# Decoder layer: S5 mixing, cross-attention and a feed-forward with expanded weights

A Trainium2 kernel in raw Bass, and a series of changes to it. Each change is traced through the code, then its result is given.

The kernel writes one instruction stream per engine inside an `nc.Block()` and orders the streams with named semaphores. The S5 phase walks `NG` groups: the sync queue loads `xa`, the vector and pool engines compute normalisation statistics, the scalar engine applies them, and the tensor engine forms `split3` products that are added back into `xa`. In the same loop the scalar, vector and pool engines combine chunks of `xu` and `yd`; a fold phase then turns these into the weights stored in `wu_d` and `wd_d`. Attention runs in `attn_loop` over PSUM slots counted by `pe_slot`, `act_hi` and `dve_slot`, and the feed-forward follows with `STEPS` bank steps per group. DRAM scratch tensors carry keys, values, weights and activations between phases, and SBUF bytes pass from one phase's buffers to the next behind semaphore waits.

## The inputs

The reference program's inputs, by name, type and shape:

~~~text
x: float32 [4, 2048, 512]
ctx_1024: float32 [4, 77, 512]
L0_attn_log_dt: float32 [64]
L0_attn_log_Lambda_real: float32 [64]
L0_attn_Lambda_imag: float32 [64]
L0_attn_V: complex64 [64, 64]
L0_attn_Vinv: complex64 [64, 64]
L0_xattn_Wq: float32 [512, 512]
L0_xattn_Wk: float32 [512, 512]
L0_xattn_Wv: float32 [512, 512]
L0_xattn_Wo: float32 [512, 512]
L0_ffn_W_exp: float32 [512, 2048]
L0_ffn_b_exp: float32 [2048]
L0_ffn_up_weights: float32 [11, 1024, 2, 2]
L0_ffn_up_bias: float32 [2048]
L0_ffn_down_weights: float32 [11, 1024, 2, 2]
L0_ffn_W_con: float32 [2048, 512]
L0_ffn_b_con: float32 [512]
L0_ffn_down_bias: float32 [512]
~~~

## The kernel

This version passes the check below. Parts that the changes do not touch are left out, as marked.

~~~python
import concourse.bass as bass
from concourse import mybir
from contextlib import ExitStack
import math
def decoder_layer(nc, x, ctxT, log_dt, log_re, lam_im, vt, vinv, wqT, wkT, wvT, woT, wexpT, bexp, upbias,
                  lo_up, lo_dn, hi_up, hi_dn, wcon, bcon, dbias, ident_in, out):
    F32, F32R, I32 = mybir.dt.float32, mybir.dt.float32r, mybir.dt.int32
    ALU = mybir.AluOpType
    ACT = mybir.ActivationFunctionType
    AX = mybir.AxisListType
    P = 128
    NB, S, D = x.shape
    HS = vt.shape[0]
    L = ctxT.shape[2] // x.shape[0]
    HID = wexpT.shape[0]
    NH = 16
    HD = D // NH
    KC = D // P
    HPC = P // HD
    CK = HPC * L
    KP = (CK + 2) // 3
    CKP = 3 * KP
    NJ = KC * 3
    V_AT = [0, 2 * HD, 5 * HD, 9 * HD]
    MC = HID // P
    LOS = 7
    HIS = 4
    LOW = lo_up.shape[1]
    GT = 512
    FOLD = 16
    T = GT // P
    NG = NB * S // GT
    GB = S // GT
    XW = D + 1
    XP = D + 2
    EPS = 1e-5
    SCALE = 1.0 / math.sqrt(HD)
    MAGIC = 1.5 * 2.0 ** 23
    C1, C2 = 6.28125, 0.001934051513671875
    C3 = 2 * math.pi - C1 - C2
    PI_CLAMP = 3.1415925
    LN2_HI, LN2_LO = 0.693145751953125, 1.428606765330187e-06
    EXP_SERIES = [1.0 / math.factorial(k) for k in range(7, 0, -1)]
    EXP_MAX = 87.0
    x_g = x.rearrange("t (g p) d -> g p t d", p=P)
    x1_d = nc.dram_tensor("x1_scratch", [NB * S, D], F32).ap()
    x2_d = nc.dram_tensor("x2_scratch", [NB * S, D], F32).ap()
# ... lines 48 to 51 left out
    kt_d = nc.dram_tensor("kt_scratch", [2, P, KC, NB * L], F32).ap()
    v_d = nc.dram_tensor("v_scratch", [2, L, NB, D], F32).ap()
    wu_d = nc.dram_tensor("wu_scratch", [MC, P, D], F32).ap()
    wd_d = nc.dram_tensor("wd_scratch", [MC, P, D], F32).ap()
# ... lines 56 to 59 left out
        def __init__(self, at):
            self.at = at
        def put(self, name, shape, dt):
            size = 4 * math.prod(shape[1:])
            t = nc.alloc_sbuf_tensor_at(name, shape, dt, offset=self.at)
            self.at += -(-size // 32) * 32
            return t
# ... lines 67 to 187 left out
    tup = wgu[:, lo_at[LOS - 1]:lo_at[LOS]]
    tdn = wgd[:, lo_at[LOS - 1]:lo_at[LOS]]
    with ExitStack() as ctx:
        def sem(name):
            return ctx.enter_context(nc.semaphore(name))
        ps = ctx.enter_context(nc.psum_tensor("ps", [P, 8, 512], F32))
        s5_loaded, ident_loaded, kctx_loaded, wv_loaded = (
            sem(n) for n in ("s5_loaded", "ident_loaded", "kctx_loaded", "wv_loaded"))
        lo_loaded = [sem("lo_up_loaded"), sem("lo_dn_loaded")]
        xu_loaded = [sem(f"xu_loaded{q}") for q in range(4)]
        bias_loaded, hiw_loaded, yd_loaded = sem("bias_loaded"), sem("hiw_loaded"), sem("yd_loaded")
        s5_act, s5_dve, s5_pe = sem("s5_act"), sem("s5_dve"), sem("s5_pe")
        r_zero, r_hi, r_lo = sem("r_zero"), sem("r_hi"), sem("r_lo")
        kv_pe, kv_hi, kv_lo = sem("kv_pe"), sem("kv_hi"), sem("kv_lo")
        kv_stored = sem("kv_stored")
        lo_step, tup_ready, tdn_ready = sem("lo_step"), sem("tup_ready"), sem("tdn_ready")
        xu_pe, bup_pe, bup_back = sem("xu_pe"), sem("bup_pe"), sem("bup_back")
        xu_back = [sem("xu_back_act"), sem("xu_back_dve")]
        x_loaded, x1_stored = sem("x_loaded"), sem("x1_stored")
        ln_step, ln_var, ln_pow, ln_ready = sem("ln_step"), sem("ln_var"), sem("ln_pow"), sem("ln_ready")
        half_ready, xn1_ready = sem("half_ready"), sem("xn1_ready")
        t1_done, hi1_done, lo1_done = sem("t1_done"), sem("hi1_done"), sem("lo1_done")
        s5_done, x1_ready = sem("s5_done"), sem("x1_ready")
        up_mul, up_add = sem("up_mul"), sem("up_add")
        dn_q, dn_p, dn_a, dn_b = sem("dn_q"), sem("dn_p"), sem("dn_a"), sem("dn_b")
        fold_pe = sem("fold_pe")
        fold_out = [sem("fold_out_act"), sem("fold_out_dve")]
        fold_stored = [sem(f"fold_stored{i}") for i in range(4)]
        upb_ready = sem("upb_ready")
        x1_loaded, x2_stored = sem("x1_loaded"), sem("x2_stored")
        wq_loaded, wq_hi, wq_lo = sem("wq_loaded"), sem("wq_hi"), sem("wq_lo")
        wo_loaded, wo_hi, wo_lo = sem("wo_loaded"), sem("wo_hi"), sem("wo_lo")
        k_zero, v_zero, k_loaded, v_loaded = sem("k_zero"), sem("v_zero"), sem("k_loaded"), sem("v_loaded")
        xn2_ready = sem("xn2_ready")
        pre_pe, pre_hi, pre_lo = sem("pre_pe"), sem("pre_hi"), sem("pre_lo")
# ... lines 223 to 232 left out
        LN_STEPS = 4
        P_SLOT = {2: 0, 3: 4, 0: 14, 1: 21}
        O_SLOT = {2: 3, 3: 7, 0: 18, 1: 20}
        X_SLOT = (9, 11, 17, 19)
        V_SLOT = (8, 10, 12, 13)
        Q_SLOT = 24
        SLOT_GROUP = [-1] * 3 + [-2] + [-1] * 3 + [-2] + [-1, 1, -1, 1, -1, -1] + [0] * 3 + [1, -1, 1, -1] + [0] * 3 + [1] * 4
        SLOTS, HI_SLOTS = 28, 24
        hi_slot = lambda n: n - sum(o < n for o in O_SLOT.values())
        STEPS = MC + KC
        def after(eng, s, n):
            if not (isinstance(n, int) and n == 0):
                eng.wait_ge(s, n)
        class Link:
            def __init__(self, eng, s, n=0):
                self.eng, self.s, self.n = eng, s, n
            def __call__(self, ins, meanwhile=None):
                self.n = self.n + 1
                ins.then_inc(self.s, 1)
                if meanwhile:
                    meanwhile()
                self.eng.wait_ge(self.s, self.n)
        class Slots:
            def __init__(self, s, per):
                self.s, self.per, self.last = s, per, per - 1
            def start(self):
                self.last -= self.per
            def done(self, ins, n):
                ins.then_inc(self.s, n - self.last)
                self.last = n
        def attn_loop(eng, body):
            inside = lambda g: lambda d: 0 <= g + d < NG
            for g in (0, 1):
                body(g, inside(g))
            with eng.Fori(2, NG - 2) as g:
                body(g, lambda d: True)
            for g in range(NG - 2, NG + 2):
                body(g, inside(g))
# ... lines 271 to 278 left out
        assert [(h, c) for h, _, _, c, _ in pieces] == [(0, 0), (1, 0), (1, 1), (2, 1), (2, 2), (3, 2)]
        def split3(pe, bank, parts, first=True, last=True):
            n = 3 * len(parts)
            i = 0
            for ah, al, bh, bl in parts:
                for a, b in ((ah, bh), (ah, bl), (al, bh)):
                    mm = pe.matmul(bank, a, b, start=first and i == 0, stop=last and i == n - 1)
                    i += 1
            return mm
        def pair(m, i, d):
            if m == 0:
                return 4 * i + 2 * d, 4 * i + 2 * d + 1, 2 * i + d
            if m == 1:
                return 4 * i + d, 4 * i + d + 2, 2 * i + d
            if m == 2:
                return i + 8 * d, i + 8 * d + 4, i + 4 * d
            return i + 4 * d, i + 4 * d + 8, i + 4 * d
# ... lines 296 to 304 left out
        def stored(sp, s, g):
            sp.wait_ge(s, (g + 1) * 16)
        block = ctx.enter_context(nc.Block())
        @block.sync
        def _(sp):
# ... lines 310 to 315 left out
            sp.dma_start(wv[:, :, :], rows(wvT)).then_inc(wv_loaded, 16)
            sp.dma_start(wgu[:, :], lo_up).then_inc(lo_loaded[0], 16)
            wexp_v = wexpT.rearrange("(c p) n -> p c n", p=P)
            for q in range(4):
                sp.dma_start(xu[:, 4 * q:4 * q + 4, 0:D], wexp_v[:, 4 * q:4 * q + 4, :]).then_inc(xu_loaded[q], 16)
                if q == 0:
                    sp.dma_start(xa[:, 0, :, :], x_g[0]).then_inc(x_loaded, 16)
            sp.dma_start(be[:, :], bexp).then_inc(bias_loaded, 16)
            sp.dma_start(ub[:, :], upbias).then_inc(bias_loaded, 16)
            sp.dma_start(ident[:, :], ident_in).then_inc(ident_loaded, 16)
            sp.dma_start(hiw[:, 0, :, :, :], hi_up).then_inc(hiw_loaded, 16)
            sp.dma_start(hiw[:, 1, :, :, :], hi_dn).then_inc(hiw_loaded, 16)
            sp.dma_start(yd[:, :, :], wcon.rearrange("(c p) n -> p c n", p=P)).then_inc(yd_loaded, 16)
            sp.dma_start(wgd[:, :], lo_dn).then_inc(lo_loaded[1], 16)
            sp.wait_ge(kv_lo, KC + NB)
            sp.dma_start(kt_d[0], raw(kth[:, :, :])).then_inc(kv_stored, 16)
            sp.dma_start(kt_d[1], raw(ktl[:, :, :])).then_inc(kv_stored, 16)
            sp.dma_start(v_d[0], raw(vsh[:, :, :])).then_inc(kv_stored, 16)
            sp.dma_start(v_d[1], raw(vsl[:, :, :])).then_inc(kv_stored, 16)
            sp.wait_ge(kv_stored, 64)
            for g in range(1, 4):
                sp.wait_ge(x_loaded, 16 * g)
                sp.dma_start(xa[:, g, :, :], x_g[g]).then_inc(x_loaded, 16)
            def s5_store(g):
                sp.wait_ge(x1_ready, KC * g + KC)
                sp.dma_start(x1_st[g], xa[:, g % 4, :, :]).then_inc(x1_stored, 16)
                stored(sp, x1_stored, g)
            with sp.Fori(0, NG - 4) as g:
                s5_store(g)
                sp.wait_ge(x_loaded, (g + 4) * 16)
                sp.dma_start(xa[:, g % 4, :, :], x_g[g + 4]).then_inc(x_loaded, 16)
            for g in range(NG - 4, NG):
                s5_store(g)
                n = g - (NG - 4)
                if n < 2:
                    after(sp, x1_loaded, n * 16)
                    sp.dma_start(x1[:, n, :, :], x1_ld[n]).then_inc(x1_loaded, 16)
            sp.dma_start(wq_raw[:, :, :], rows(wqT)).then_inc(wq_loaded, 16)
            def store_fold(half, d):
                for j in range(4):
                    for out in fold_out:
                        sp.wait_ge(out, 8 * half + 2 * j + 2)
                    four = slice(4 * j, 4 * j + 4)
                    sp.dma_start(d[four].rearrange("m p n -> p m n"), fold[:, four, :]).then_inc(fold_stored[j], 16)
            def load_k(b):
                for hl, t in ((0, kh), (1, kl)):
                    for h in range(HPC):
                        sp.dma_start(raw(t[h * HD:(h + 1) * HD, b % 2, :, h * L:(h + 1) * L]),
                                     kt_d[hl, h * HD:(h + 1) * HD, :, b * L:(b + 1) * L]).then_inc(k_loaded, 16)
            def load_v(b):
                for hl, t in ((0, vh), (1, vl)):
                    for h, r, n, c, at in pieces:
                        to = V_AT[c] + h * HD
                        src = v_d[hl, r:r + n, b, :].rearrange("k (f n) -> k f n", f=KC)
                        sp.dma_start(raw(t[at:at + n, :, to:to + HD]),
                                     src[:, :, h * HD:(h + 1) * HD]).then_inc(v_loaded, 16)
            def load_x1(g):
                sp.wait_ge(x1_loaded, g * 16)
                sp.dma_start(x1[:, g % 4, :, :], x1_ld[g]).then_inc(x1_loaded, 16)
            store_fold(0, wu_d)
            load_x1(2)
            sp.wait_ge(k_zero, 1)
            load_k(0)
            store_fold(1, wd_d)
            sp.wait_ge(v_zero, 1)
            load_v(0)
            sp.dma_start(wo_raw[:, :, :], rows(woT)).then_inc(wo_loaded, 16)
            sp.wait_ge(k_loaded, 16 * 2 * HPC)
            load_k(1)
            load_x1(3)
            def store_x2(g):
                sp.wait_ge(dve_slot, SLOTS * g + O_SLOT[3] + 1)
                sp.dma_start(x2_g[g - 2], x1[:, (g + 2) % 4, :, :]).then_inc(x2_stored, 16)
                sp.wait_ge(x2_stored, (g - 1) * 16)
            def turn(g):
                sp.wait_ge(x1_loaded, g * 16 + 32)
                store_x2(g)
                sp.dma_start(x1[:, (g + 2) % 4, :, :], x1_ld[g + 2]).then_inc(x1_loaded, 16)
            for b in range(NB):
                g = GB * b
# ... lines 396 to 400 left out
                if b < NB - 1:
                    sp.wait_ge(s_done, T * g)
                    load_k(b + 1)
                sp.wait_ge(pe_slot, SLOTS * g + V_SLOT[-1] + 1)
                load_v(b)
# ... lines 406 to 412 left out
            def load_w(ms):
                for m in ms:
                    for t, d in ((wu_raw, wu_d), (wd_raw, wd_d)):
                        sp.dma_start(t[m][:, :], d[m]).then_inc(w_loaded[m], 16)
# ... lines 417 to 433 left out
            def store_out(g):
                sp.wait_ge(out_ready, T * g + T)
                sp.dma_start(out_g[g], x2[:, g % 2, :, :]).then_inc(out_stored, 16)
                stored(sp, out_stored, g)
# ... lines 438 to 444 left out
        def _(pool):
            nc.gpsimd.memset(rh[:, :, :].bitcast(F32), 0.0)
            nc.gpsimd.memset(rl[:, :, :].bitcast(F32), 0.0).then_inc(r_zero, 1)
            link = Link(pool, lo_step)
            def paths(w, up, loaded, ready, stages=range(1, LOS)):
                pool.wait_ge(loaded, 16)
                for s in stages:
                    n = 2 ** s
# ... lines 453 to 456 left out
                    else:
                        new = new.rearrange("p (h o) -> p h o", o=2)
                        old = old.unsqueeze(2).broadcast_to([P, MC * n, 2])
                    ins = nc.gpsimd.tensor_tensor(new, new, old, ALU.mult)
                    if s < LOS - 1:
                        link(ins)
                    else:
                        ins.then_inc(ready, 1)
            paths(wgu, True, lo_loaded[0], tup_ready)
            nc.gpsimd.memset(mhalf[:, :], -0.5).then_inc(half_ready, 1)
            def rsqrt(n, read, count):
                after(pool, read, count)
                pool.wait_ge(half_ready, 1)
                pool.wait_ge(ln_var, n + 1)
                nc.gpsimd.tensor_tensor(rstd[:, :], var_e[:, :], mhalf[:, :], ALU.pow).then_inc(ln_pow, 1)
                pool.wait_ge(ln_pow, n + 1)
                nc.gpsimd.tensor_tensor(nmr[:, :], nmean[:, :], rstd[:, :], ALU.mult).then_inc(ln_ready, 1)
            rsqrt(0, xn1_ready, 0)
            rsqrt(1, xn1_ready, T)
            pool.wait_ge(yd_loaded, 16)
            def body(g, m, i, _more, ahead):
                md = HIS - 1 - m
                after(pool, dn_b, 2 * g)
                after(pool, dn_a, 2 * g)
                pool.wait_ge(hiw_loaded, 32)
                for d in range(2):
                    ca, cb, q = pair(md, i, d)
                    nc.gpsimd.tensor_tensor(td[:, d, 1, :], yd[:, cb, :],
                                            hiw[:, 1, md, q, 2:3].broadcast_to([P, D]), ALU.mult).then_inc(dn_p, 1)
                pool.wait_ge(dn_p, 2 * g + 2)
                pool.wait_ge(dn_q, 2 * g + 2)
                if ahead:
                    rsqrt(g + 2, xn1_ready, T * (g + 2))
                for d in range(2):
                    ca, cb, q = pair(md, i, d)
                    nc.gpsimd.tensor_tensor(yd[:, ca, :], td[:, d, 0, :], td[:, d, 1, :], ALU.add).then_inc(dn_a, 1)
                for d in range(2):
                    ca, cb, q = pair(m, i, d)
                    for o, c in ((0, ca), (1, cb)):
                        pool.wait_ge(up_mul, 8 * g + 4 * d + 4)
                        pool.wait_ge(bup_back, 1)
                        nc.gpsimd.tensor_tensor(xu[:, c, 0:XW], tu[:, d, 2 * o, 0:XW], tu[:, d, 2 * o + 1, 0:XW],
                                                ALU.add).then_inc(up_add, 1)
            def down_paths(m):
                if m:
                    stages = {1: range(1, LOS - 2), 2: [LOS - 2], 3: [LOS - 1]}[m]
                    paths(wgd, False, lo_loaded[1], tdn_ready, stages)
            s5_loop(pool, body, down_paths)
            rsqrt(NG, xn1_ready, T * NG)
            pool.wait_ge(fold_pe, MC)
            pool.wait_ge(upb_ready, 1)
            nc.gpsimd.memset(kh[:, :, :, :].bitcast(F32), 0.0)
            nc.gpsimd.memset(kl[:, :, :, :].bitcast(F32), 0.0).then_inc(k_zero, 1)
            pool.wait_ge(fold_pe, 2 * MC)
            nc.gpsimd.memset(vh[:, :, :].bitcast(F32), 0.0)
            nc.gpsimd.memset(vl[:, :, :].bitcast(F32), 0.0)
            for e in es:
                z = nc.gpsimd.memset(e[:, :, CK:CKP], 0.0)
            z.then_inc(v_zero, 1)
            pool.wait_ge(v_zero, 1)
            def norm(g, has):
                if not has(0):
                    return
                if has(1):
                    rsqrt(NG + 1 + g, xn2_ready, g + 1)
                for t in range(T):
                    pool.wait_ge(rinv_ready, T * g + t + 1)
                    e = es[t % 2][:, :, 0:CK].rearrange("p f (h k) -> p f h k", k=L)
                    r = rinv[:, t % 2, :].rearrange("p (f h) -> p f h", f=KC)
                    for f in range(KC):
                        mul = nc.gpsimd.tensor_tensor(e[:, f], e[:, f], r[:, f].unsqueeze(2).broadcast_to([P, HPC, L]), ALU.mult)
                    mul.then_inc(p_ready, 1)
            attn_loop(pool, norm)
            rsqrt(2 * NG, xn2_ready, NG)
            pool.wait_ge(ob_loaded, 32)
            nc.gpsimd.tensor_tensor(ob[:, :], ob[:, :], ob2[:, :], ALU.add).then_inc(ob_ready, 1)
            pool.wait_ge(ob_ready, 1)
            def bias(g, more):
                pool.wait_ge(xn3_ready, g + 1)
                for t in range(T):
                    add = nc.gpsimd.tensor_tensor(x2[:, g % 2, t, :], x2[:, g % 2, t, :], ob[:, :], ALU.add)
                add.then_inc(x2b_ready, 1)
                if more:
                    rsqrt(2 * NG + 1 + g, xn3_ready, g + 1)
# ... lines 541 to 544 left out
        def _(act):
            A = nc.scalar.activation
# ... lines 547 to 549 left out
            A(col(14), col(12), ACT.Sin, scale=0.5).then_inc(s5_act, 1)
            def apply_tile(xs, xn, t):
                return A(xn[:, t, :], xs[:, t, :], ACT.Identity, bias=nmr[:, t:t + 1], scale=rstd[:, t:t + 1])
            def apply(xs, xn, ready):
                for t in range(T):
                    ins = apply_tile(xs, xn, t)
                ins.then_inc(ready, 1)
            def apply1(g):
                act.wait_ge(ln_ready, g + 1)
                after(act, t1_done, KC * g)
                for t in range(T):
                    apply_tile(xa[:, g % 4], xn1, t).then_inc(xn1_ready, 1)
            def hi1(g):
                for c in range(KC):
                    act.wait_ge(t1_done, KC * g + c + 1)
                    A(xt1h[:, g % 2, c, :], ps[:, c, :], ACT.Copy).then_inc(hi1_done, 1)
            for f in range(KC):
                act.wait_ge(kv_pe, f + 1)
                A(kth[:, f, :], ps[:, 4 + f, 0:NB * L], ACT.Copy).then_inc(kv_hi, 1)
            act.wait_ge(r_zero, 1)
            for k in range(NB):
                act.wait_ge(s5_pe, k + 1)
                if k < NB - 1:
                    act.wait_ge(s5_dve, 4 + k)
                for h in range(2):
                    half = slice(h * HS, (h + 1) * HS)
                    hi = A(rh[half, k, half], ps[half, k, 0:HS], ACT.Copy, scale=2.0)
                hi.then_inc(r_hi, 1)
                if k == NB - 1:
                    apply1(0)
                act.wait_ge(kv_pe, KC + k + 1)
                A(vsh[:, k, :], ps[0:L, 4 + k, :], ACT.Copy).then_inc(kv_hi, 1)
            for c in range(0, MC, 2):
                act.wait_ge(xu_pe, c + 1)
                A(xu[:, c, 0:D], ps[:, 4 + c % 4, :], ACT.Copy).then_inc(xu_back[0], 1)
            hi1(0)
            apply1(1)
            act.wait_ge(kv_stored, 64)
            act.wait_ge(hiw_loaded, 32)
            act.wait_ge(xu_back[1], MC // 2)
            act.wait_ge(bup_back, 1)
            def body(g, m, i, more, ahead):
                if more:
                    after(act, s5_done, KC * g)
                    hi1(g + 1)
                for d in range(2):
                    after(act, up_add, 4 * g)
                    ca, cb, q = pair(m, i, d)
                    for o in range(2):
                        A(tu[:, d, 2 * o, 0:XW], xu[:, ca, 0:XW], ACT.Copy, scale=hiw[:, 0, m, q, 2 * o:2 * o + 1]).then_inc(up_mul, 1)
                        A(tu[:, d, 2 * o + 1, 0:XW], xu[:, cb, 0:XW], ACT.Copy, scale=hiw[:, 0, m, q, 2 * o + 1:2 * o + 2]).then_inc(up_mul, 1)
                if ahead:
                    apply1(g + 2)
            s5_loop(act, body)
            act.wait_ge(up_add, 4 * NG)
            act.wait_ge(dn_a, 2 * NG)
            act.wait_ge(dn_b, 2 * NG)
            def fold_piece(n):
                act.wait_ge(fold_pe, n + 1)
                if n >= FOLD:
                    act.wait_ge(fold_stored[n % FOLD // 4], 16)
                A(fold[:, n % FOLD, :], ps[:, n % 8, :], ACT.Copy).then_inc(fold_out[0], 1)
            def apply2(g):
                act.wait_ge(ln_ready, NG + g + 1)
                apply(x1[:, g % 4], xn2, xn2_ready)
# ... lines 615 to 618 left out
            for c in range(KC):
                act.wait_ge(pre_pe, c + 1)
                A(xt2h[:, c, :], ps[:, 4 + c, :], ACT.Copy).then_inc(pre_hi, 1)
            act.wait_ge(wq_loaded, 16)
            A(wqh[:, :, :], wq_raw[:, :, :], ACT.Copy).then_inc(wq_hi, 1)
            for n in range(MC, 2 * MC, 2):
                fold_piece(n)
            for c in range(KC):
                act.wait_ge(pre_pe, KC + c + 1)
                A(qh[:, c, :], ps[:, 4 + c, :], ACT.Copy).then_inc(pre_hi, 1)
            for j in range(4):
                act.wait_ge(fold_stored[j], 16 * 2)
            def apply3(g):
                act.wait_ge(ln_ready, 2 * NG + g + 1)
                apply(x2[:, g % 2], xn3, xn3_ready)
            def split_w(m):
                act.wait_ge(w_loaded[m], 32)
                A(wuh[m][:, :], wu_raw[m][:, :], ACT.Copy).then_inc(w_hi, 1)
                A(wdh[m][:, :], wd_raw[m][:, :], ACT.Copy).then_inc(w_hi, 1)
            his = Slots(act_hi, HI_SLOTS)
            def attn_act(g, has):
                his.start()
                if isinstance(g, int) and g == NG + 1:
                    for c in range(KC):
                        act.wait_ge(pre3_pe, c + 1)
                        A(xt3h[:, 0, c, :], ps[:, c, :], ACT.Copy).then_inc(pre3_hi, 1)
                    split_w(2)
                    split_w(3)
                def hi(out, n):
                    act.wait_ge(pe_slot, SLOTS * g + n + 1)
                    bank = ps[:, 4 + n % 4, :]
                    if len(out.shape) == 3:
                        bank = bank[0:KP].rearrange("p (j n) -> p j n", j=4)
                    his.done(A(out, bank, ACT.Copy), hi_slot(n))
                def hi_p(t, d):
                    if has(d):
                        for q in range(3):
                            hi(pth[:, 4 * q:4 * q + 4, t * P:(t + 1) * P], P_SLOT[t] + q)
                def hi_x(c):
                    if has(1):
                        hi(xt2h[:, c, :], X_SLOT[c])
                def hi_v(f):
                    if has(-1):
                        hi(aoh[:, f, :], V_SLOT[f])
                def hi_q(o):
                    if has(1):
                        hi(qh[:, o, :], Q_SLOT + o)
                def exp(t):
                    if has(0):
                        act.wait_ge(e_ready, T * g + t + 1)
                        e = es[t % 2][:, :, 0:CK]
                        A(e, e, ACT.Exp, scale=SCALE).then_inc(exp_done, 1)
# ... lines 671 to 694 left out
                if isinstance(g, int) and g == 0:
                    act.wait_ge(wo_loaded, 16)
                    A(woh[:, :, :], wo_raw[:, :, :], ACT.Copy).then_inc(wo_hi, 1)
            attn_loop(act, attn_act)
            act.wait_ge(x2_stored, 16 * (NG - 2))
            def up_hi(g, k, n_gelu, m):
                bank = ps[:, 4 + (k + 2) % 4, :]
                act.wait_ge(pe_step, STEPS * g + k + 3)
                A(bank, bank, ACT.Gelu, bias=up_b[:, m:m + 1]).then_inc(act_gelu, 1)
                act.wait_ge(act_gelu, MC * g + n_gelu + 3)
                A(gth[:, m % 4, :], bank, ACT.Copy).then_inc(act_step, 1)
            up_hi(0, -2, -2, 0)
            up_hi(0, -1, -1, 1)
            def ffn_act(g, last):
                k = 0
                for m in range(MC):
# ... lines 711 to 714 left out
                    if m == 8 and not last:
                        for c in range(KC):
                            act.wait_ge(pe_step, STEPS * g + k + 3)
                            A(xt3h[:, (g + 1) % 2, c, :], ps[:, 4 + (k + 2) % 4, :], ACT.Copy).then_inc(act_step, 1)
                            k += 1
                    if last and m >= MC - 2:
# ... lines 721 to 728 left out
        def _(dve):
            V = nc.vector
# ... lines 731 to 773 left out
            def spread(xs, tiles):
                for t in tiles:
                    ins = V.bn_stats(st[:, t, :], xs[:, t, :])
                return ins
# ... lines 778 to 790 left out
            def stats(n, xs, *others):
                spread(xs, range(T)).then_inc(ln_step, 1)
                moments(n, *others)
            def stats1(g, *others):
                dve.wait_ge(x_loaded, 16 * g + 16)
                stats(g, xa[:, g % 4], *others)
            sub = lambda o, a, b: V.tensor_tensor(o, a, b.bitcast(F32), ALU.subtract)
            for f in range(KC):
                dve.wait_ge(kv_hi, f + 1)
                sub(ktl[:, f, :], ps[:, 4 + f, 0:NB * L], kth[:, f, :]).then_inc(kv_lo, 1)
            for k in range(NB):
                dve.wait_ge(s5_pe, k + 1)
# ... lines 803 to 805 left out
                dve.wait_ge(kv_hi, KC + k + 1)
                sub(vsl[:, k, :], ps[0:L, 4 + k, :], vsh[:, k, :]).then_inc(kv_lo, 1)
                if k == 1:
                    stats1(0)
# ... lines 810 to 816 left out
            def lo1(g):
                for c in range(KC):
                    dve.wait_ge(hi1_done, KC * g + c + 1)
                    sub(xt1l[:, g % 2, c, :], ps[:, c, :], xt1h[:, g % 2, c, :]).then_inc(lo1_done, 1)
            for c in range(1, MC, 2):
                dve.wait_ge(xu_pe, c + 1)
                V.tensor_copy(xu[:, c, 0:D], ps[:, 4 + c % 4, :]).then_inc(xu_back[1], 1)
            stats1(1)
            dve.wait_ge(bup_pe, 1)
            V.tensor_copy(xu[:, :, D], ps[:, 4, 0:MC]).then_inc(bup_back, 1)
            lo1(0)
            dve.wait_ge(hiw_loaded, 32)
            dve.wait_ge(yd_loaded, 16)
            def body(g, m, i, more, ahead):
                md = HIS - 1 - m
                def product(d, r):
                    ca, cb, q = pair(md, i, d)
                    mul = V.tensor_scalar(td[:, d, 2 * r, :], yd[:, ca, :], hiw[:, 1, md, q, r:r + 1], None, ALU.mult)
                    if r == 1:
                        mul.then_inc(dn_q, 1)
                products = [lambda d=d, r=r: product(d, r) for d in range(2) for r in range(2)]
                after(dve, dn_a, 2 * g)
                after(dve, dn_b, 2 * g)
                if ahead:
                    stats1(g + 2, products)
                else:
                    for p in products:
                        p()
                for d in range(2):
                    ca, cb, q = pair(md, i, d)
                    dve.wait_ge(dn_p, 2 * g + d + 1)
                    dve.wait_ge(dn_q, 2 * g + d + 1)
                    V.scalar_tensor_tensor(yd[:, cb, :], yd[:, cb, :], hiw[:, 1, md, q, 3:4], td[:, d, 2, :],
                                           ALU.mult, ALU.add).then_inc(dn_b, 1)
                if more:
                    lo1(g + 1)
                for c in range(KC):
                    dve.wait_ge(s5_done, KC * g + c + 1)
                    xs = xa[:, g % 4, :, c * P:(c + 1) * P]
                    V.tensor_tensor(xs, xs, ps[:, 4 + c, :].rearrange("p (t n) -> p t n", t=T), ALU.add).then_inc(x1_ready, 1)
            s5_loop(dve, body)
            dve.wait_ge(up_add, 4 * NG)
            V.tensor_tensor(up_b[:, :], xu[:, :, D], ub[:, :], ALU.add).then_inc(upb_ready, 1)
            dve.wait_ge(dn_a, 2 * NG)
            def fold_piece(n):
                dve.wait_ge(fold_pe, n + 1)
                if n >= FOLD:
                    dve.wait_ge(fold_stored[n % FOLD // 4], 16)
                V.tensor_copy(fold[:, n % FOLD, :], ps[:, n % 8, :]).then_inc(fold_out[1], 1)
            def spread2(g, tiles):
                if tiles[0] == 0:
                    dve.wait_ge(x1_loaded, 16 * g + 16)
                ins = spread(x1[:, g % 4], tiles)
                if tiles[-1] == T - 1:
                    ins.then_inc(ln_step, 1)
            def moments2(g):
                moments(NG + g)
# ... lines 874 to 890 left out
            def stats3(g):
                dve.wait_ge(x2_loaded, 16 * g + 16)
                stats(2 * NG + g, x2[:, g % 2])
            def split_w(m):
                for i, (hi, lo, whole) in enumerate(((wuh, wul, wu_raw), (wdh, wdl, wd_raw))):
                    dve.wait_ge(w_hi, 2 * m + i + 1)
                    sub(lo[m][:, :], whole[m][:, :], hi[m][:, :]).then_inc(w_lo, 1)
# ... lines 898 to 900 left out
                def lo(out, hi, n):
                    dve.wait_ge(act_hi, HI_SLOTS * g + hi_slot(n) + 1)
                    bank = ps[:, 4 + n % 4, :]
                    if len(out.shape) == 3:
                        bank = bank[0:KP].rearrange("p (j n) -> p j n", j=4)
                    los.done(sub(out, bank, hi), n)
                def lo_p(t, d):
                    if has(d):
                        for q in range(3):
                            part = lambda w: w[:, 4 * q:4 * q + 4, t * P:(t + 1) * P]
                            lo(part(ptl), part(pth), P_SLOT[t] + q)
                def lo_x(c):
                    if has(1):
                        lo(xt2l[:, c, :], xt2h[:, c, :], X_SLOT[c])
                def lo_v(f):
                    if has(-1):
                        lo(aol[:, f, :], aoh[:, f, :], V_SLOT[f])
                def lo_q(o):
                    if has(1):
                        lo(ql[:, o, :], qh[:, o, :], Q_SLOT + o)
                def residual(t, d):
                    if has(d):
                        dve.wait_ge(pe_slot, SLOTS * g + O_SLOT[t] + 1)
                        xs = x1[:, (g + d + 4) % 4, t, :]
                        los.done(V.tensor_tensor(xs, xs, ps[:, 4 + O_SLOT[t] % 4, :], ALU.add), O_SLOT[t])
# ... lines 926 to 995 left out
            def up_lo(g, k, m):
                dve.wait_ge(act_step, STEPS * g + k + 3)
                sub(gtl[:, m % 4, :], ps[:, 4 + (k + 2) % 4, :], gth[:, m % 4, :]).then_inc(dve_step, 1)
# ... lines 999 to 1027 left out
        def _(pe):
            def two(bank, a, b, c, d):
                pe.matmul(bank, a, b, start=True, stop=False)
                return pe.matmul(bank, c, d, start=False, stop=True)
            pe.wait_ge(kctx_loaded, 32)
            for f in range(KC):
                for k in range(KC):
                    mm = pe.matmul(ps[:, 4 + f, 0:NB * L], wk[:, k, f * P:(f + 1) * P], cT[:, k, :], start=(k == 0), stop=(k == KC - 1))
                mm.then_inc(kv_pe, 1)
            flat = lambda w: w[:, :, :].rearrange("q a p -> q (a p)")
            pe.wait_ge(s5_dve, 2)
            U = (flat(ur2), flat(ui2), flat(un2))
            pe.wait_ge(wv_loaded, 16)
            for k in range(NB):
# ... lines 1042 to 1045 left out
                else:
# ... lines 1047 to 1049 left out
                    if k < NB - 1:
                        two(ps[0:HS, k, 128:256], avr[:, :], wr, avn[:, :], wi)
                        mm = two(ps[0:HS, k, 256:384], avr[:, :], wi, avi[:, :], wr)
                mm.then_inc(s5_pe, 1)
                pe.wait_ge(kv_lo, k + 1)
                for c in range(KC):
                    mm = pe.matmul(ps[0:L, 4 + k, :], cT[:, c, k * L:(k + 1) * L], wv[:, c, :], start=(c == 0), stop=(c == KC - 1))
                mm.then_inc(kv_pe, 1)
            pe.wait_ge(tup_ready, 1)
            for c in range(MC):
                if c % 4 == 0:
                    pe.wait_ge(xu_loaded[c // 4], 16)
                if c < 4:
                    pe.wait_ge(kv_lo, KC + c + 1)
                else:
                    pe.wait_ge(xu_back[c % 2], (c - 4) // 2 + 1)
                pe.matmul(ps[:, 4 + c % 4, :], tup[:, c * P:(c + 1) * P], xu[:, c, 0:D], start=True, stop=True).then_inc(xu_pe, 1)
            pe.wait_ge(bias_loaded, 32)
            pe.wait_ge(xu_back[0], (MC - 4) // 2 + 1)
            for c in range(MC):
                mm = pe.matmul(ps[:, 4, c:c + 1], tup[:, c * P:(c + 1) * P], be[:, c:c + 1], start=True, stop=True)
            mm.then_inc(bup_pe, 1)
            pe.wait_ge(ident_loaded, 16)
            def t1(g):
                for t in range(T):
                    pe.wait_ge(xn1_ready, T * g + t + 1)
                    for c in range(KC):
# ... lines 1077 to 1079 left out
                        if t == T - 1:
                            mm.then_inc(t1_done, 1)
            pe.wait_ge(r_lo, NB)
            t1(0)
# ... lines 1084 to 1086 left out
            def body(g, s, more):
                if more:
                    t1(g + 1)
                after(pe, x1_ready, KC * g)
                for c in range(KC):
                    pe.wait_ge(lo1_done, KC * g + c + 1)
                    for j in range(NB):
                        sl = slice(j * P, (j + 1) * P)
                        r_h = rh[:, 0:NB - j, :].rearrange("p k n -> p (k n)")
                        r_l = rl[:, 0:NB - j, :].rearrange("p k n -> p (k n)")
                        mm = split3(pe, ps[:, 4 + c, j * P:NB * P], [(xt1h[:, s, c, sl], xt1l[:, s, c, sl], r_h, r_l)],
                                    first=(j == 0), last=(j == NB - 1))
                    mm.then_inc(s5_done, 1)
            body(0, 0, True)
            body(1, 1, True)
            with pe.Fori(1, NG // 2 - 1) as h:
                body(2 * h, 0, True)
                body(2 * h + 1, 1, True)
            body(NG - 2, 0, True)
            body(NG - 1, 1, False)
            pe.wait_ge(up_add, 4 * NG)
            pe.wait_ge(x1_ready, KC * NG)
            def turn2(bank, c):
                for t in range(T):
                    mm = pe.transpose(bank[:, t * P:(t + 1) * P], xn2[:, t, c * P:(c + 1) * P], ident[:, :])
                return mm
            def query(bank, o):
                cols = slice(o * P, (o + 1) * P)
                return split3(pe, bank, [(wqh[:, k, cols], wql[:, k, cols], xt2h[:, k, :], xt2l[:, k, :]) for k in range(KC)])
            def fold_bank(n):
                if n >= 8:
                    pe.wait_ge(fold_out[n % 2], (n - 8) // 2 + 1)
                return ps[:, n % 8, :]
            for n in range(MC):
                bank = fold_bank(n)
                for k in range(KC):
                    mm = pe.transpose(bank[:, k * P:(k + 1) * P], xu[:, n, k * P:(k + 1) * P], ident[:, :])
                mm.then_inc(fold_pe, 1)
            for out in fold_out:
                pe.wait_ge(out, MC // 2)
            pe.wait_ge(xn2_ready, 1)
            for k in range(KC):
                turn2(ps[:, 4 + k, :], k).then_inc(pre_pe, 1)
            pe.wait_ge(dn_a, 2 * NG)
            pe.wait_ge(dn_b, 2 * NG)
            pe.wait_ge(tdn_ready, 1)
            for n in range(MC, 2 * MC):
                c = n - MC
                if c == 4:
                    pe.wait_ge(pre_lo, KC)
                pe.matmul(fold_bank(n), tdn[:, c * P:(c + 1) * P], yd[:, c, :], start=True, stop=True).then_inc(fold_pe, 1)
            for out in fold_out:
                pe.wait_ge(out, MC)
            pe.wait_ge(wq_lo, 1)
            for o in range(KC):
                query(ps[:, 4 + o, :], o).then_inc(pre_pe, 1)
            def turn3(bank, c):
                for t in range(T):
                    mm = pe.transpose(bank[:, t * P:(t + 1) * P], xn3[:, t, c * P:(c + 1) * P], ident[:, :])
                return mm
            slots = Slots(pe_slot, SLOTS)
            def attn_pe(g, has):
                slots.start()
                def bank(n):
                    last = SLOTS * g + n - 4
                    if isinstance(g, int):
                        while last >= 0 and not 0 <= last // SLOTS + SLOT_GROUP[last % SLOTS] < NG:
                            last -= 4
                        last = max(last, -1)
                    after(pe, dve_slot, last + 1)
                    return ps[:, 4 + n % 4, :]
                def scores(t):
# ... lines 1159 to 1169 left out
                    for f in range(KC):
                        mm = split3(pe, ps[:, f, 0:CK], [(qh[:, f, tok], ql[:, f, tok], kh[:, b, f, :], kl[:, b, f, :])])
                    mm.then_inc(s_done, 1)
                def turn_p(t, d):
                    if not has(d):
# ... lines 1175 to 1182 left out
                def turn_x(c):
                    if not has(1):
                        return
                    if c == 0:
                        pe.wait_ge(xn2_ready, g + 2)
                    slots.done(turn2(bank(X_SLOT[c]), c), X_SLOT[c])
# ... lines 1189 to 1240 left out
            def up(bank, m, s, first):
                if first:
                    pe.wait_ge(w_lo, 2 * m + 1)
                return split3(pe, bank, [(wuh[m][:, k * P:(k + 1) * P], wul[m][:, k * P:(k + 1) * P], xt3h[:, s, k, :], xt3l[:, s, k, :])
                                         for k in range(KC)])
            pe.wait_ge(pre3_lo, KC)
            pe.wait_ge(dve_slot, SLOTS * NG + O_SLOT[1] + 1)
            for m in range(2):
                up(ps[:, 4 + m, :], m, 0, True).then_inc(pe_step, 1)
            pe.wait_ge(dve_slot, SLOTS * (NG + 1) + O_SLOT[3] + 1)
            def ffn_pe(g, last):
                k = 0
                first = isinstance(g, int) and g == 0
                def bank():
                    pe.wait_ge(dve_step, STEPS * g + max(k - 1, 1))
                    return ps[:, 4 + (k + 2) % 4, :]
                for m in range(MC):
# ... lines 1258 to 1273 left out
                    for t in range(T):
# ... lines 1275 to 1277 left out
                        if m == MC - 1:
                            mm.then_inc(acc_done, 1)
            ffn_pe(0, False)
            with pe.Fori(1, NG - 1) as g:
# ... lines 1282 to 1300 left out
def kernel(**inputs):
# ... lines 1302 to 1338 left out
    for name, a in arrays.items():
        feed[f"in_{name}"] = a
        aps.append(nc.dram_tensor(f"in_{name}", a.shape, mybir.dt.from_np(a.dtype), kind="ExternalInput").ap())
    out = nc.dram_tensor("out_x", arrays["x"].shape, mybir.dt.float32, kind="ExternalOutput").ap()
# ... lines 1343 to 1346 left out
~~~

## The check

Each version is built for the chip and then run in the instruction-level simulator with its race detector on. The run must end, and the outputs must be finite and agree with the reference within bounds. A version can fail by a data race (a PSUM bank conflict among them), a semaphore race, a deadlock, NaN or inf, wrong values, a read of memory that it has not written, or a refusal by the build. The simulator fills memory that was never written with NaN and refuses most reads of bytes that still belong to an earlier tile.

## Change 1, to the kernel above

This one passes the check and is taken as given; a later change starts from it.

~~~diff
--- before.py
+++ after.py
@@ -199,7 +199,7 @@
         s5_act, s5_dve, s5_pe = sem("s5_act"), sem("s5_dve"), sem("s5_pe")
         r_zero, r_hi, r_lo = sem("r_zero"), sem("r_hi"), sem("r_lo")
         kv_pe, kv_hi, kv_lo = sem("kv_pe"), sem("kv_hi"), sem("kv_lo")
-        kv_stored = sem("kv_stored")
+        kt_stored, v_stored = sem("kt_stored"), sem("v_stored")
         lo_step, tup_ready, tdn_ready = sem("lo_step"), sem("tup_ready"), sem("tdn_ready")
         xu_pe, bup_pe, bup_back = sem("xu_pe"), sem("bup_pe"), sem("bup_back")
         xu_back = [sem("xu_back_act"), sem("xu_back_dve")]
@@ -325,17 +325,28 @@
             sp.dma_start(ident[:, :], ident_in).then_inc(ident_loaded, 16)
             sp.dma_start(hiw[:, 0, :, :, :], hi_up).then_inc(hiw_loaded, 16)
             sp.dma_start(hiw[:, 1, :, :, :], hi_dn).then_inc(hiw_loaded, 16)
-            sp.dma_start(yd[:, :, :], wcon.rearrange("(c p) n -> p c n", p=P)).then_inc(yd_loaded, 16)
-            sp.dma_start(wgd[:, :], lo_dn).then_inc(lo_loaded[1], 16)
-            sp.wait_ge(kv_lo, KC + NB)
-            sp.dma_start(kt_d[0], raw(kth[:, :, :])).then_inc(kv_stored, 16)
-            sp.dma_start(kt_d[1], raw(ktl[:, :, :])).then_inc(kv_stored, 16)
-            sp.dma_start(v_d[0], raw(vsh[:, :, :])).then_inc(kv_stored, 16)
-            sp.dma_start(v_d[1], raw(vsl[:, :, :])).then_inc(kv_stored, 16)
-            sp.wait_ge(kv_stored, 64)
-            for g in range(1, 4):
+            yd_v = wcon.rearrange("(c p) n -> p c n", p=P)
+            def load_yd(q):
+                sp.dma_start(yd[:, 4 * q:4 * q + 4, :], yd_v[:, 4 * q:4 * q + 4, :]).then_inc(yd_loaded, 16)
+            def load_x(g):
                 sp.wait_ge(x_loaded, 16 * g)
                 sp.dma_start(xa[:, g, :, :], x_g[g]).then_inc(x_loaded, 16)
+            sp.wait_ge(kv_lo, KC)
+            sp.dma_start(kt_d[0], raw(kth[:, :, :])).then_inc(kt_stored, 16)
+            sp.dma_start(kt_d[1], raw(ktl[:, :, :])).then_inc(kt_stored, 16)
+            load_yd(0)
+            sp.wait_ge(kt_stored, 32)
+            load_x(1)
+            load_yd(1)
+            sp.wait_ge(kv_lo, KC + NB)
+            sp.dma_start(v_d[0], raw(vsh[:, :, :])).then_inc(v_stored, 16)
+            sp.dma_start(v_d[1], raw(vsl[:, :, :])).then_inc(v_stored, 16)
+            load_yd(2)
+            sp.wait_ge(v_stored, 32)
+            load_x(2)
+            load_yd(3)
+            load_x(3)
+            sp.dma_start(wgd[:, :], lo_dn).then_inc(lo_loaded[1], 16)
             def s5_store(g):
                 sp.wait_ge(x1_ready, KC * g + KC)
                 sp.dma_start(x1_st[g], xa[:, g % 4, :, :]).then_inc(x1_stored, 16)
@@ -473,7 +484,7 @@
                 nc.gpsimd.tensor_tensor(nmr[:, :], nmean[:, :], rstd[:, :], ALU.mult).then_inc(ln_ready, 1)
             rsqrt(0, xn1_ready, 0)
             rsqrt(1, xn1_ready, T)
-            pool.wait_ge(yd_loaded, 16)
+            pool.wait_ge(yd_loaded, 16 * 4)
             def body(g, m, i, _more, ahead):
                 md = HIS - 1 - m
                 after(pool, dn_b, 2 * g)
@@ -584,7 +595,7 @@
                 A(xu[:, c, 0:D], ps[:, 4 + c % 4, :], ACT.Copy).then_inc(xu_back[0], 1)
             hi1(0)
             apply1(1)
-            act.wait_ge(kv_stored, 64)
+            act.wait_ge(v_stored, 32)
             act.wait_ge(hiw_loaded, 32)
             act.wait_ge(xu_back[1], MC // 2)
             act.wait_ge(bup_back, 1)
@@ -826,7 +837,7 @@
             V.tensor_copy(xu[:, :, D], ps[:, 4, 0:MC]).then_inc(bup_back, 1)
             lo1(0)
             dve.wait_ge(hiw_loaded, 32)
-            dve.wait_ge(yd_loaded, 16)
+            dve.wait_ge(yd_loaded, 16 * 4)
             def body(g, m, i, more, ahead):
                 md = HIS - 1 - m
                 def product(d, r):
~~~

## Change 2, on top of change 1

~~~diff
--- before.py
+++ after.py
@@ -484,7 +484,7 @@
                 nc.gpsimd.tensor_tensor(nmr[:, :], nmean[:, :], rstd[:, :], ALU.mult).then_inc(ln_ready, 1)
             rsqrt(0, xn1_ready, 0)
             rsqrt(1, xn1_ready, T)
-            pool.wait_ge(yd_loaded, 16 * 4)
+            pool.wait_ge(yd_loaded, 16)
             def body(g, m, i, _more, ahead):
                 md = HIS - 1 - m
                 after(pool, dn_b, 2 * g)
~~~

The change lowers the pool engine's wait on `yd_loaded` from 64 to 16, while `yd` is still loaded by four DMAs on that semaphore. Two things are to be checked: whether `yd_loaded` at 16 means that the `yd[:, cb, :]` chunks of the first `body` have landed, and whether any other wait of the pool engine orders those reads after all four `load_yd` calls.

`load_yd(q)` fills chunks 4q to 4q + 3 of `yd` and adds 16, so the counts 16, 32, 48 and 64 belong to four DMAs. In the first `body`, `m` and `i` are 0, `md` is 4 - 1 - 0 = 3, and `pair(3, 0, d)` gives `cb` as 8 and 12. Chunk 8 belongs to `load_yd(2)`, which brings the count to 48, and chunk 12 to `load_yd(3)`. A count of 16 covers neither.

Before that read, `after(pool, dn_b, 0)` and `after(pool, dn_a, 0)` emit no wait. `rsqrt(1, xn1_ready, T)` rests on `stats1(1)`, which waits for `x_loaded` at 32; that DMA is issued ahead of `load_yd(2)`. The `hiw_loaded` DMAs are issued before every `load_yd`. The vector engine's wait for 64 reaches the pool engine first through `dn_q`, which it awaits after both `dn_p` products.

The Trainium skill's page "DMA: Bandwidth & Descriptors" makes the full completion count the ordering an author has. The product reading `yd[:, 8, :]` has none against `load_yd(2)`: a data race.

Verdict: it fails with a data race.

Result: the version failed with a data race.

~~~text
RaceCondition: Single-core race (core 0)
READ(yd_70) without proper synchronization with prior op WRITE(yd_70) that updates yd_loaded to 48, but this READ only waited on yd_loaded >= 16. The prior op is SDMA packets on HWDGE queue of SP (qSPDynamicHW) engines 0,1,2,3,4,5,6,7,8,9,10,11,12,13,14,15 (#26 on engine 0).
Prior Instruction I-263 :  SP DMACopy out=[dt.float32@yd_70_set+4096:[[8192, 128], [512, 4], [1, 512]]] in=[dt.float32@in_wcon_set+524288:[[512, 128], [65536, 4], [1, 512]]] queue=qSPDynamicHW mode=Copy oob_is_err=True cce_op=AluOpType.bypass single_packet=False ant_dge_precooked=True  update:S[yd_loaded]+=16
[cut]
~~~

## Change 3, to the kernel above

~~~diff
--- before.py
+++ after.py
@@ -1117,24 +1117,27 @@
                 if n >= 8:
                     pe.wait_ge(fold_out[n % 2], (n - 8) // 2 + 1)
                 return ps[:, n % 8, :]
+            pe.wait_ge(dn_a, 2 * NG)
+            pe.wait_ge(dn_b, 2 * NG)
+            pe.wait_ge(tdn_ready, 1)
             for n in range(MC):
-                bank = fold_bank(n)
-                for k in range(KC):
-                    mm = pe.transpose(bank[:, k * P:(k + 1) * P], xu[:, n, k * P:(k + 1) * P], ident[:, :])
-                mm.then_inc(fold_pe, 1)
+                if n == 4:
+                    pe.wait_ge(x1_ready, KC * NG)
+                pe.matmul(fold_bank(n), tdn[:, n * P:(n + 1) * P], yd[:, n, :], start=True, stop=True).then_inc(fold_pe, 1)
             for out in fold_out:
                 pe.wait_ge(out, MC // 2)
             pe.wait_ge(xn2_ready, 1)
             for k in range(KC):
                 turn2(ps[:, 4 + k, :], k).then_inc(pre_pe, 1)
-            pe.wait_ge(dn_a, 2 * NG)
-            pe.wait_ge(dn_b, 2 * NG)
-            pe.wait_ge(tdn_ready, 1)
+            pe.wait_ge(up_add, 4 * NG)
             for n in range(MC, 2 * MC):
                 c = n - MC
                 if c == 4:
                     pe.wait_ge(pre_lo, KC)
-                pe.matmul(fold_bank(n), tdn[:, c * P:(c + 1) * P], yd[:, c, :], start=True, stop=True).then_inc(fold_pe, 1)
+                bank = fold_bank(n)
+                for k in range(KC):
+                    mm = pe.transpose(bank[:, k * P:(k + 1) * P], xu[:, c, k * P:(k + 1) * P], ident[:, :])
+                mm.then_inc(fold_pe, 1)
             for out in fold_out:
                 pe.wait_ge(out, MC)
             pe.wait_ge(wq_lo, 1)
~~~

The change makes the tensor engine fold the `tdn` and `yd` products first and the `xu` transposes second, moving the waits accordingly. Two things are to be checked: whether the pool engine's memsets of `kh` and `kl`, released by `fold_pe` at `MC`, leave intact all that the transposes still read, and whether `store_fold(0, wu_d)` and `store_fold(1, wd_d)` each store the half meant for their buffer.

The pool engine zeroes `kh` and `kl` after `pool.wait_ge(fold_pe, MC)` and `pool.wait_ge(upb_ready, 1)`. In the kernel before the change those counts mark two readers: the transposes of `xu`, and the vector engine's read of `xu[:, :, D]`. `xu` is the one buffer both read, and its bytes are what the key buffers take over.

Now the first `MC` increments of `fold_pe` come from `tdn` by `yd` matmuls. `upb_ready` needs `up_add` at `4 * NG` and no transpose, so the memsets are released while every `xu` transpose still lies ahead, in pieces `MC` to `2 * MC - 1`. The tensor engine meanwhile waits for `fold_out`, `xn2_ready`, `up_add` and `pre_lo`, none of which follows a memset, and the memsets wait for no `xu` transpose. The transposes read `xu` unordered with the memset of `kh`, and the zeros can destroy weights.

The sync queue is unchanged: `store_fold(0, wu_d)` now stores the `yd` products and `store_fold(1, wd_d)` the `xu` transposes, a swap. That second fault shows only in output values, so the race over `xu` is met first.

Verdict: it fails with a data race.

Result: the version failed with a data race.

~~~text
RaceCondition: Single-core race (core 0)
READ(xu_69) without proper synchronization with prior op WRITE(kh_114) which is Pool instruction #183, but this READ is only synchronized with Pool instructions through #182.
Prior Instruction I-1298 :  PL Memset wait:S[upb_ready]>=1 out=[dt.float32@kh_114_set:[[2464, 128], [1, 2464]]] mode=Const constant=0 
Current Instruction I-6436 :  PE Matmult out=[dt.float32@ps_set+2944:[[4096, 128], [1, 128]]] in=[dt.float32@ident_49_set:[[128, 128], [1, 128]], dt.float32@xu_69_set+2954:[[8224, 128], [1, 128]]] start_tensor_calc=True stop_tensor_calc=True is_transpose=True tile_size=(128, 128) tile_position=(0, 0)  update:S[fold_pe]++1
~~~

## Change 4, to the kernel above

~~~diff
--- before.py
+++ after.py
@@ -513,6 +513,11 @@
             for e in es:
                 z = nc.gpsimd.memset(e[:, :, CK:CKP], 0.0)
             z.then_inc(v_zero, 1)
+            pool.wait_ge(fold_pe, 2 * MC)
+            pool.wait_ge(upb_ready, 1)
+            for b in range(2):
+                nc.gpsimd.memset(kh[:, b].bitcast(F32), 0.0)
+                nc.gpsimd.memset(kl[:, b].bitcast(F32), 0.0).then_inc(k_zero, 1)
             pool.wait_ge(v_zero, 1)
             def norm(g, has):
                 if not has(0):
@@ -559,10 +564,12 @@
                 after(act, t1_done, KC * g)
                 for t in range(T):
                     apply_tile(xa[:, g % 4], xn1, t).then_inc(xn1_ready, 1)
+            def hi1_piece(g, c):
+                act.wait_ge(t1_done, KC * g + c + 1)
+                A(xt1h[:, g % 2, c, :], ps[:, c, :], ACT.Copy).then_inc(hi1_done, 1)
             def hi1(g):
                 for c in range(KC):
-                    act.wait_ge(t1_done, KC * g + c + 1)
-                    A(xt1h[:, g % 2, c, :], ps[:, c, :], ACT.Copy).then_inc(hi1_done, 1)
+                    hi1_piece(g, c)
             for f in range(KC):
                 act.wait_ge(kv_pe, f + 1)
                 A(kth[:, f, :], ps[:, 4 + f, 0:NB * L], ACT.Copy).then_inc(kv_hi, 1)
~~~

The change adds per-half memsets of `kh` and `kl` on the pool engine after the `es` memsets, each pair incrementing `k_zero`, and factors `hi1_piece` out of `hi1`. Two things are to be checked: whether `load_k(1)`, which waits on `k_loaded`, follows the last memset of its half, and whether `load_k(0)`, released by `k_zero` at 1, follows every memset of the bytes it fills.

`load_k(1)` follows `v_zero` at 1 and `k_loaded`. The `v_zero` increment sits on the last `es` memset, ahead of the new lines, so nothing orders that load after the memsets with `b` at 1.

`load_k(0)` is released by `k_zero` at 1, which the older memset of the whole `kl` gives. The new memsets with `b` at 0 come later, after `fold_pe` at `2 * MC`, and can erase loaded keys.

The first new memset, of `kh[:, 0]`, also rewrites bytes of the older `kh` memset. Between them the pool engine waits on `fold_pe` and `upb_ready`, which the tensor and vector engines give without waiting for `k_zero`; its `v_zero` wait comes afterwards. By the Trainium skill's "GPSIMD Engine Reference", completion gates only what waits on an instruction's semaphore. This older memset precedes `load_k(0)`, so it is the earlier of the unordered writers. On a chip this pair alone is harmless, because both write 0.0 and each core serves its own partitions in order; the check still counts it as a race.

Verdict: it fails with a data race.

Result: the version failed with a data race.

~~~text
RaceCondition: Single-core race (core 0)
WRITE(kh_114) without proper synchronization with prior op WRITE(kh_114) which is Pool instruction #183, but this WRITE is only synchronized with Pool instructions through #182.
Prior Instruction I-1298 :  PL Memset wait:S[upb_ready]>=1 out=[dt.float32@kh_114_set:[[2464, 128], [1, 2464]]] mode=Const constant=0 
Current Instruction I-1307 :  PL Memset wait:S[upb_ready]>=1 out=[dt.float32@kh_114_set:[[2464, 128], [1, 1232]]] mode=Const constant=0 
~~~
